# A change to a kernel

A Trainium2 kernel in Tile for eight cores. Each change is traced through the code before it is run; then its result is given, and at the end why.

## The inputs

From the reference program:

~~~python
kernel_name = 'mk_seq_preln_d1_jaxref_r8_45be99'
~~~

The reference program's inputs, by name, type and shape, before any split over the cores:

~~~text
L0_attn_x: bfloat16 [4, 512, 256]
L0_attn_Wq: bfloat16 [256, 2048]
L0_attn_Wk: bfloat16 [256, 512]
L0_attn_Wv: bfloat16 [256, 512]
L0_attn_Wo: bfloat16 [2048, 256]
L0_attn_gq: bfloat16 [128]
L0_attn_gk: bfloat16 [128]
L0_ffn_w_router: bfloat16 [8, 256]
L0_ffn_wg: bfloat16 [8, 640, 256]
L0_ffn_wu: bfloat16 [8, 640, 256]
L0_ffn_wd: bfloat16 [8, 256, 640]
L0_ffn_sg: bfloat16 [2, 640, 256]
L0_ffn_su: bfloat16 [2, 640, 256]
L0_ffn_sd: bfloat16 [2, 256, 640]
~~~

## The kernel

This version passes the check below.

~~~python
from concourse import bass, mybir
ACT = mybir.ActivationFunctionType
ALU = mybir.AluOpType
AX = mybir.AxisListType
BF = mybir.dt.bfloat16
FH = mybir.dt.float16
F32 = mybir.dt.float32
I32 = mybir.dt.int32
U32 = mybir.dt.uint32
REDO_AT = 4
NOSYNC = mybir.DependencyInfo(mybir.DependencyClass.NoSync, mybir.DependencyReason.DATA)
def input_shard_spec():
    return {"L0_attn_x": (("core_a", "core_b"), None, None)}
def kernel(tc, ins, outs):
    nc = tc.nc
    out = outs[0]
    x = ins["L0_attn_x"]
    Wq, Wk, Wv, Wo = (ins["L0_attn_" + n] for n in ("Wq", "Wk", "Wv", "Wo"))
    gq, gk = ins["L0_attn_gq"], ins["L0_attn_gk"]
    wr = ins["L0_ffn_w_router"]
    wg, wu, wd = ins["L0_ffn_wg"], ins["L0_ffn_wu"], ins["L0_ffn_wd"]
    sg, su, sd = ins["L0_ffn_sg"], ins["L0_ffn_su"], ins["L0_ffn_sd"]
    V, S, G, T = nc.vector, nc.scalar, nc.gpsimd, nc.tensor
    pid = nc.partition_id()
    par = pid % 2
    with tc.sbuf_pool(name="w", bufs=1) as wp, tc.sbuf_pool(name="aw", bufs=2) as aw, tc.psum_pool(name="ps", bufs=1) as ps:
        ap = wp
        S.preload_act_table_set("natural_log_exp_and_others")
        x_sb = ap.tile([128, 4, 256], BF, name="x_sb")
        xr = x[0].rearrange("(j p) h -> p j h", p=128)
        nc.sync.dma_start(out=x_sb[:, 0:2], in_=xr[:, 0:2])
        nc.sync.dma_start(out=x_sb[:, 2:4], in_=xr[:, 2:4])
        g_col = wp.tile([128, 2], BF, name="g_col")
        nc.gpsimd.dma_start(out=g_col[:, 0:1], in_=gq[:].rearrange("(p o) -> p o", o=1))
        nc.gpsimd.dma_start(out=g_col[:, 1:2], in_=gk[:].rearrange("(p o) -> p o", o=1))
        wk_sb = ap.tile([128, 2, 512], BF, name="wk_sb")
        wv_sb = ap.tile([128, 2, 512], BF, name="wv_sb")
        wq_sb = ap.tile([128, 2, 2048], BF, name="wq_sb", tag="t10")
        wo_sb = ap.tile([128, 16, 256], BF, name="wo_sb")
        nc.sync.dma_start(out=wk_sb[:], in_=Wk[:, :].rearrange("(k p) c -> p k c", p=128))
        wqr = Wq[:, :].rearrange("(k p) c -> p k c", p=128)
        for c in range(2):
            nc.sync.dma_start(out=wq_sb[:, :, c * 1024 : (c + 1) * 1024], in_=wqr[:, :, c * 1024 : (c + 1) * 1024])
        nc.sync.dma_start(out=wv_sb[:], in_=Wv[:, :].rearrange("(k p) c -> p k c", p=128))
        nc.sync.dma_start(out=wo_sb[:], in_=Wo[:, :].rearrange("(k p) c -> p k c", p=128))
        WgS = wp.tile([128, 2, 1280], BF, name="WgS")
        WuS = wp.tile([128, 2, 1280], BF, name="WuS")
        WdS = wp.tile([128, 5, 512], BF, name="WdS")
        Wg = wp.tile([128, 2, 5120], BF, name="Wg")
        Wu = wp.tile([128, 2, 5120], BF, name="Wu")
        Wd = wp.tile([128, 5, 2048], BF, name="Wd")
        def bank(nm, shape=(128, 512), dt=F32):
            return ps.tile(list(shape), dt, tag="S", bufs=3, name=nm)
        def obank(nm, shape=(128, 512), dt=F32):
            return ps.tile(list(shape), dt, tag="O", bufs=2, name=nm)
        def tbank(nm, shape=(128, 512), dt=FH):
            return ps.tile(list(shape), dt, tag="t", bufs=2, name=nm)
        wz = ap.tile([128, 512], BF, name="wz")
        V.memset(wz[:], 0.0)
        idh = wp.tile([128, 128], FH, name="idh")
        V.memset(idh[:], 0.0)
        G.affine_select(out=idh[:], in_=idh[:], pattern=[[-1, 128]], compare_op=ALU.not_equal, fill=1.0, base=0, channel_multiplier=1)
        eps5 = wp.tile([128, 1], F32, name="eps5")
        V.memset(eps5[:], 1e-5)
        eps6 = wp.tile([128, 1], F32, name="eps6")
        V.memset(eps6[:], 1e-6)
        eps6s = wp.tile([128, 1], F32, name="eps6s")
        V.memset(eps6s[:], 128e-6)
        vaug = ap.tile([128, 4, 4, 129], FH, name="vaug")
        V.memset(vaug[:, :, :, 128:129], 1.0)
        PTs = [[], []]
        for j in range(2):
            for b in range(2):
                pt = ap.tile([128, 4, 256 * (j + 1)], BF, name=f"pt{j}{b}", tag=f"pt{j}{b}")
                V.memset(pt[:, :, 256 * j + 128 : 256 * j + 192], 0.0)
                PTs[j].append(pt)
        ones_b = wp.tile([128, 128], BF, name="ones_b")
        V.memset(ones_b[:], 1.0)
        idf = wp.tile([128, 128], F32, name="idf")
        V.memset(idf[:], 0.0)
        warm = tbank("warm", dt=F32)
        for _ in range(9):
            T.matmul(warm[:], lhsT=wz[:, 0:128], rhs=wz[:], start=True, stop=True)
        og = wp.tile([128, 2], BF, name="og")
        V.memset(og[:, 0:1], 1.0)
        xhT = ap.tile([128, 2, 512], FH, name="xhT")
        xqT = ap.tile([128, 2, 256], FH, name="xqT")
        kT = ap.tile([128, 4, 512], FH, name="kT")
        sck = ap.tile([128, 16], F32, name="sck")
        qT = ap.tile([128, 16, 256], FH, name="qT", tag="t8")
        OT = ap.tile([128, 16, 256], FH, name="OT")
        x1 = wp.tile([128, 2, 256], F32, name="x1")
        def rsqrt(dst, src, eps, n):
            ln = S.activation(dst, src, ACT.Ln, bias=eps[:])
            S.activation(dst, dst, ACT.Exp, scale=-0.5)
            return ln
        st = ap.tile([128, 4, 6], F32, name="st")
        mv = ap.tile([128, 4, 2], F32, name="mv")
        rs = ap.tile([128, 4, 1], F32, name="rs")
        xh = ap.tile([128, 4, 256], FH, name="xh")
        for jj in range(2):
            for j in (2 * jj, 2 * jj + 1):
                V.bn_stats(st[:, j, :], x_sb[:, j, :])
                V.bn_aggr(mv[:, j, :], st[:, j, :])
            rsqrt(rs[:, 2 * jj : 2 * jj + 2, 0], mv[:, 2 * jj : 2 * jj + 2, 1], eps5, 2)
            for j in (2 * jj, 2 * jj + 1):
                V.tensor_scalar(xh[:, j, :], x_sb[:, j, :], mv[:, j, 0:1], rs[:, j, :], op0=ALU.subtract, op1=ALU.mult)
        for k in range(2):
            t = tbank("xt")
            for j in range(4):
                T.transpose(t[:, j * 128 : (j + 1) * 128], xh[:, j, k * 128 : (k + 1) * 128], idh[:])
            (S.copy if k else V.tensor_copy)(xhT[:, k, :], t[:])
        G.affine_select(out=idf[:], in_=idf[:], pattern=[[-1, 128]], compare_op=ALU.not_equal, fill=1.0, base=0, channel_multiplier=1)
        gg = wp.tile([128, 1], F32, name="gg")
        G.tensor_tensor(gg[:], g_col[:, 0:1], g_col[:, 1:2], op=ALU.mult)
        G.tensor_tensor(og[:, 1:2], gg[:], gg[:], op=ALU.mult)
        mask2 = wp.tile([128, 2, 64], BF, name="mask2")
        G.memset(mask2[:], 1.0)
        G.affine_select(out=mask2[:], in_=mask2[:], pattern=[[1, 2], [2, 64]], compare_op=ALU.is_ge, fill=0.0, base=0, channel_multiplier=-1)
        par2 = wp.tile([128, 2], F32, name="par2")
        G.memset(par2[:, 0:1], 0.0)
        G.memset(par2[:, 1:2], 1.0)
        V.tensor_copy(
            xqT[:].rearrange("p (k o) i -> p k o i", o=1),
            xhT[:].rearrange("p k (i two) -> p k two i", two=2)[:, :, bass.ds(par, 1), :],
        )
        ss = ps.tile([128, 16, 2], F32, tag="wo", bufs=1, name="ss")
        skr = ap.tile([128, 16], F32, name="skr")
        bnd = ap.tile([128, 16], F32, name="bnd")
        bad = ap.tile([128, 16], BF, name="bad")
        def proj_k(c):
            for kv in (2 * c, 2 * c + 1):
                kp = bank("kp")
                for k in range(2):
                    T.matmul(kp[:], lhsT=wk_sb[:, k, kv * 128 : (kv + 1) * 128], rhs=xhT[:, k, :], start=k == 0, stop=k == 1)
                ksq = aw.tile([128, 512], BF, name="ksq")
                S.activation(ksq[:], kp[:], ACT.Square)
                V.tensor_scalar(kT[:, kv, :], kp[:], gg[:], None, op0=ALU.mult)
                for kb in range(4):
                    T.matmul(ss[:, kv * 4 + kb, :], lhsT=ksq[:, kb * 128 : (kb + 1) * 128], rhs=og[:], start=True, stop=True)
            r = slice(8 * c, 8 * c + 8)
            rsqrt(skr[:, r], ss[:, r, 0], eps6s, 8)
            V.tensor_tensor(bnd[:, r], ss[:, r, 1], skr[:, r], op=ALU.mult)
            V.tensor_tensor(bnd[:, r], bnd[:, r], skr[:, r], op=ALU.mult)
            V.scalar_tensor_tensor(sck[:, r], bnd[:, r], 32.0, skr[:, r], op0=ALU.is_le, op1=ALU.mult)
            G.tensor_scalar(bad[:, r], bnd[:, r], 32.0, None, op0=ALU.is_gt)
        def proj_v(kb):
            vp = bank("vp")
            for k in range(2):
                T.matmul(vp[:], lhsT=xhT[:, k, kb * 128 : (kb + 1) * 128], rhs=wv_sb[:, k, :], start=k == 0, stop=k == 1)
            S.copy(vaug[:, kb, :, 0:128], vp[:].rearrange("p (kv d) -> p kv d", kv=4))
        def proj_q(j, g):
            qp = (obank if j == 0 and g < 2 else bank)("qp")
            for k in range(2):
                T.matmul(qp[:], lhsT=xqT[:, k, j * 128 : (j + 1) * 128], rhs=wq_sb[:, k, g * 512 : (g + 1) * 512], start=k == 0, stop=k == 1)
            qn = aw.tile([128, 4, 128], FH, name="qn")
            qs = aw.tile([128, 4, 1], F32, name="qs")
            junk = aw.tile([128, 128], BF, name="junk")
            for h in range(4):
                S.activation(junk[:], qp[:, h * 128 : (h + 1) * 128], ACT.Square, scale=128.0**-0.5, accum_out=qs[:, h, :])
            rsqrt(qs[:, :, 0], qs[:, :, 0], eps6, 4)
            V.tensor_tensor(qn[:], qp[:].rearrange("p (u d) -> p u d", d=128), qs[:].to_broadcast([128, 4, 128]), op=ALU.mult)
            t = tbank("qt")
            for h in range(4):
                T.transpose(t[:, h * 128 : (h + 1) * 128], qn[:, h, :], idh[:])
            V.tensor_copy(qT[:, 4 * g : 4 * g + 4, j * 128 : (j + 1) * 128], t[:].rearrange("p (h n) -> p h n", h=4))
        wo_ps = [None]
        wo_first = [None]
        def project_out(j, g, on):
            if wo_ps[0] is None:
                wo_ps[0] = ps.tile([128, 2, 256], F32, tag="wo", bufs=1, name="wo_ps")
            t = tbank("ot")
            for h in range(4):
                T.transpose(t[:, h * 128 : (h + 1) * 128], on[:, h, :], idh[:])
            V.tensor_copy(OT[:, 4 * g : 4 * g + 4, j * 128 : (j + 1) * 128], t[:].rearrange("p (h n) -> p h n", h=4))
            for h in range(4):
                m = T.matmul(wo_ps[0][:, j, :], lhsT=OT[:, 4 * g + h, j * 128 : (j + 1) * 128], rhs=wo_sb[:, 4 * g + h, :], start=wo_first[0] is None, stop=g == 3 and h == 3, skip_group_check=True)
                if wo_first[0] is None:
                    wo_first[0] = m
                else:
                    tc.add_manual_dep(m.ins, wo_first[0].ins.name, NOSYNC, reason="bank cleared first")
        def attention(j, g):
            PT = PTs[j][g % 2]
            for kb in range(2 * j + 2):
                half = kb == 2 * j + 1
                q0 = j * 128 + (64 if half else 0)
                n = 64 if half else 128
                off = kb * 128 + (64 if half else 0)
                sp = bank("sp")
                T.matmul(
                    sp[:, 0 : 4 * n].rearrange("p (h n) -> p h n", n=n),
                    lhsT=kT[:, g, kb * 128 : (kb + 1) * 128],
                    rhs=qT[:, 4 * g : 4 * g + 4, q0 : (j + 1) * 128],
                    start=True,
                    stop=True,
                )
                S.activation(PT[:, :, off : off + n], sp[:, 0 : 4 * n].rearrange("p (h n) -> p h n", n=n), ACT.Exp, scale=sck[:, g * 4 + kb : g * 4 + kb + 1])
                if kb >= 2 * j:
                    V.tensor_tensor(PT[:, :, off : off + 64], PT[:, :, off : off + 64], mask[:].rearrange("p (o i) -> p o i", o=1).to_broadcast([128, 4, 64]), op=ALU.mult)
            on = aw.tile([128, 4, 128], FH, name="on")
            for hp in range(2):
                op = obank("op", (128, 2, 129))
                for i in range(2):
                    for kb in range(2 * j + 2):
                        T.matmul(op[:, i, :], lhsT=PT[:, 2 * hp + i, kb * 128 : (kb + 1) * 128], rhs=vaug[:, kb, g, :], start=kb == 0, stop=kb == 2 * j + 1)
                rl = aw.tile([128, 2, 1], F32, name="rl")
                V.reciprocal(rl[:], op[:, :, 128:129])
                V.tensor_tensor(on[:, 2 * hp : 2 * hp + 2, :], op[:, :, 0:128], rl[:].to_broadcast([128, 2, 128]), op=ALU.mult)
            project_out(j, g, on)
        mask = wp.tile([128, 64], BF, name="mask")
        parc = wp.tile([128, 1], F32, name="parc")
        proj_k(0)
        proj_q(0, 0)
        G.tensor_copy(mask[:], mask2[:, bass.ds(par, 1), :].rearrange("p o i -> p (o i)"))
        G.tensor_copy(parc[:], par2[:, bass.ds(par, 1)])
        proj_v(0)
        proj_v(1)
        proj_q(0, 1)
        proj_k(1)
        idb = wp.tile([128, 128], BF, name="idb")
        G.tensor_copy(idb[:], idf[:])
        tri = wp.tile([128, 128], BF, name="tri")
        G.affine_select(out=tri[:], in_=ones_b[:], pattern=[[1, 128]], compare_op=ALU.is_gt, fill=0.0, base=0, channel_multiplier=-1)
        io8 = wp.tile([128, 8], U32, name="io8")
        G.iota(io8[:], pattern=[[1, 8]], base=0, channel_multiplier=0)
        io_i = wp.tile([128, 128], I32, name="io_i")
        G.iota(io_i[:], pattern=[[1, 128]], base=1, channel_multiplier=0)
        iota = wp.tile([128, 128], BF, name="iota")
        G.tensor_copy(iota[:], io_i[:])
        wr_sb = wp.tile([8, 256], BF, name="wr_sb")
        nc.gpsimd.dma_start(out=wr_sb[:], in_=wr[:, :])
        xo_sb = wp.tile([128, 2, 256], BF, name="xo_sb")
        nc.gpsimd.dma_start(
            out=xo_sb[:],
            in_=x[0].rearrange("(j p two) h -> two p j h", p=128, two=2)[bass.ds(par, 1)].rearrange("o p j h -> p (o j) h"),
        )
        nc.sync.dma_start_transpose(out=WgS[:], in_=sg[:, :, :].rearrange("e i h -> (e i) h"))
        nc.sync.dma_start_transpose(out=WuS[:], in_=su[:, :, :].rearrange("e i h -> (e i) h"))
        nc.sync.dma_start_transpose(out=WdS[:], in_=sd[:, :, :].rearrange("e h i -> (e h) i"))
        for e in range(0, 8, 2):
            nc.sync.dma_start_transpose(out=Wg[:, :, e * 640 : (e + 2) * 640], in_=wg[e : e + 2].rearrange("e i h -> (e i) h"))
            nc.sync.dma_start_transpose(out=Wu[:, :, e * 640 : (e + 2) * 640], in_=wu[e : e + 2].rearrange("e i h -> (e i) h"))
            nc.sync.dma_start_transpose(out=Wd[:, :, e * 256 : (e + 2) * 256], in_=wd[e : e + 2].rearrange("e h i -> (e h) i"))
        st2 = wp.tile([128, 2, 6], F32, name="st2")
        mv2 = wp.tile([128, 2, 2], F32, name="mv2")
        rs2 = wp.tile([128, 2, 1], F32, name="rs2")
        x2b = wp.tile([128, 2, 256], BF, name="x2b")
        x1T = wp.tile([128, 2, 256], F32, name="x1T")
        wsum = wp.tile([128, 8], F32, name="wsum")
        onf = wp.tile([128, 128], F32, name="onf")
        G.memset(onf[:], 1.0)
        x2Tb = wp.tile([128, 2, 256], BF, name="x2Tb")
        wrT = wp.tile([128, 2, 8], F32, name="wrT")
        neg = wp.tile([128, 2, 8], F32, name="neg")
        sc = wp.tile([128, 2, 8], F32, name="sc")
        top = wp.tile([128, 2, 8], F32, name="top")
        tix = wp.tile([128, 2, 8], U32, name="tix")
        hit = wp.tile([128, 2, 8, 2], F32, name="hit")
        mk = wp.tile([128, 2, 8], F32, name="mk")
        mkb = wp.tile([128, 2, 8], BF, name="mkb")
        den = wp.tile([128, 2, 1], F32, name="den")
        comb = wp.tile([128, 2, 8], BF, name="comb")
        combf = wp.tile([128, 2, 8], F32, name="combf")
        keep = wp.tile([128, 1], F32, name="keep")
        V.memset(keep[:], 1.0)
        pos = wp.tile([128, 2, 8], F32, name="pos")
        def router_weights():
            wrp = tbank("wrp", (128, 2, 8), BF)
            for k in range(2):
                T.transpose(wrp[:, k, :], wr_sb[:, k * 128 : (k + 1) * 128], idb[0:8, 0:8])
            V.tensor_copy(wrT[:], wrp[:])
            wsp = tbank("wsum_ps", (128, 8), F32)
            for k in range(2):
                T.matmul(wsp[:], lhsT=onf[:], rhs=wrT[:, k, :], start=k == 0, stop=k == 1)
            V.tensor_copy(wsum[:], wsp[:])
        def residual(j):
            V.tensor_tensor(x1[:, j, :], wo_ps[0][:, j, :], xo_sb[:, j, :], op=ALU.add)
        def norm2(j):
            tps = tbank("x1t", (128, 2, 128), F32)
            for k in range(2):
                T.transpose(tps[:, k, :], x1[:, j, k * 128 : (k + 1) * 128], idf[:])
            V.bn_stats(st2[:, j, :], x1[:, j, :])
            V.tensor_copy(x1T[:, :, j * 128 : (j + 1) * 128], tps[:])
            V.bn_aggr(mv2[:, j, :], st2[:, j, :])
            ln = rsqrt(rs2[:, j, :], mv2[:, j, 1:2], eps5, 1)
            V.tensor_scalar(x2b[:, j, :], x1[:, j, :], mv2[:, j, 0:1], rs2[:, j, :], op0=ALU.subtract, op1=ALU.mult)
            return ln
        def flip(j):
            tps = tbank("x2t", (128, 2, 128), BF)
            for k in range(2):
                T.transpose(tps[:, k, :], x2b[:, j, k * 128 : (k + 1) * 128], idb[:])
            S.copy(x2Tb[:, :, j * 128 : (j + 1) * 128], tps[:])
        def route(j):
            lg = tbank("lg", (128, 8), F32)
            for k in range(2):
                T.matmul(lg[:], lhsT=x1T[:, k, j * 128 : (j + 1) * 128], rhs=wrT[:, k, :], start=k == 0, stop=k == 1)
            V.scalar_tensor_tensor(neg[:, j, :], wsum[:], mv2[:, j, 0:1], lg[:], op0=ALU.mult, op1=ALU.subtract)
            V.tensor_scalar(neg[:, j, :], neg[:, j, :], rs2[:, j, :], 86.0, op0=ALU.mult, op1=ALU.min)
            ex = S.activation(sc[:, j, :], neg[:, j, :], ACT.Exp)
            V.tensor_scalar(sc[:, j, :], sc[:, j, :], 1.0, None, op0=ALU.add)
            V.reciprocal(sc[:, j, :], sc[:, j, :])
            V.max(top[:, j, :], sc[:, j, :])
            V.max_index(tix[:, j, :], top[:, j, :], sc[:, j, :])
            V.tensor_tensor(
                hit[:, j],
                tix[:, j, 0:2].rearrange("p (o i) -> p o i", o=1).to_broadcast([128, 8, 2]),
                io8[:].rearrange("p (e o) -> p e o", o=1).to_broadcast([128, 8, 2]),
                op=ALU.is_equal,
            )
            V.tensor_tensor(mkb[:, j, :], hit[:, j, :, 0], hit[:, j, :, 1], op=ALU.add)
            V.tensor_tensor(mk[:, j, :], hit[:, j, :, 0], hit[:, j, :, 1], op=ALU.add)
            pp = tbank("pp", (128, 8), F32)
            T.matmul(pp[:], lhsT=tri[:], rhs=mkb[:, j, :], start=True, stop=j == 0)
            if j:
                T.matmul(pp[:], lhsT=ones_b[:], rhs=mkb[:, 0, :], start=False, stop=True)
            V.scalar_tensor_tensor(pos[:, j, :], pp[:], 1.0, mk[:, j, :], op0=ALU.add, op1=ALU.mult)
            V.tensor_tensor(den[:, j, :], top[:, j, 0:1], top[:, j, 1:2], op=ALU.add)
            V.reciprocal(den[:, j, :], den[:, j, :])
            V.scalar_tensor_tensor(combf[:, j, :], sc[:, j, :], den[:, j, :], mk[:, j, :], op0=ALU.mult, op1=ALU.mult)
            V.tensor_copy(comb[:, j, :], combf[:, j, :])
            return ex
        attention(0, 0)
        proj_q(0, 2)
        attention(0, 1)
        proj_q(0, 3)
        proj_q(1, 0)
        attention(0, 2)
        proj_v(2)
        proj_q(1, 1)
        attention(0, 3)
        proj_v(3)
        proj_q(1, 2)
        router_weights()
        residual(0)
        norm2(0)
        flip(0)
        attention(1, 0)
        proj_q(1, 3)
        route(0)
        attention(1, 1)
        attention(1, 2)
        attention(1, 3)
        acc = ps.tile([128, 2, 256], F32, tag="wo", bufs=1, name="acc")
        first = [None]
        def accum(j, lhsT, rhs, stop=False):
            m = T.matmul(acc[:, j, :], lhsT=lhsT, rhs=rhs, start=first[0] is None, stop=stop, skip_group_check=True)
            if first[0] is None:
                first[0] = m
            else:
                tc.add_manual_dep(m.ins, first[0].ins.name, NOSYNC, reason="bank cleared first")
            return m
        silus = []
        def glu(dst, n, jobs):
            gp = bank("gp")
            up = obank("up")
            for i, (wgs, wus, rhs) in enumerate(jobs):
                for k in range(2):
                    T.matmul(gp[:, i * n : (i + 1) * n], lhsT=wgs[k], rhs=rhs[k], start=k == 0, stop=k == 1)
            for i, (wgs, wus, rhs) in enumerate(jobs):
                for k in range(2):
                    T.matmul(up[:, i * n : (i + 1) * n], lhsT=wus[k], rhs=rhs[k], start=k == 0, stop=k == 1)
            m = len(jobs) * n
            gs = aw.tile([128, 512], BF, name="gs", bufs=3)
            silus.append(S.activation(gs[:, 0:m], gp[:, 0:m], ACT.Silu))
            V.tensor_tensor(dst, gs[:, 0:m], up[:, 0:m], op=ALU.mult)
        aS = wp.tile([128, 2, 10, 128], BF, name="aS")
        def shared(j):
            for c in range(0, 10, 4):
                jobs = []
                its = range(c, min(c + 4, 10))
                for it in its:
                    sl = slice(it * 128, (it + 1) * 128)
                    jobs.append(([WgS[:, k, sl] for k in range(2)], [WuS[:, k, sl] for k in range(2)], [x2Tb[:, k, j * 128 : (j + 1) * 128] for k in range(2)]))
                glu(aS[:, j, c : its[-1] + 1, :].rearrange("p a b -> p (a b)"), 128, jobs)
            for it in range(10):
                e, i = divmod(it, 5)
                accum(j, aS[:, j, it, :], WdS[:, i, e * 256 : (e + 1) * 256])
        Gm = wp.tile([128, 2, 8, 128], BF, name="Gm", tag="pt11")
        ws = wp.tile([128, 8], F32, name="ws")
        GT = wp.tile([128, 8, 2, 128], BF, name="GT", tag="pt10")
        xe = [wp.tile([128, 1024], BF, name=f"xe{k}", tag=f"pt0{k}") for k in range(2)]
        aR = wp.tile([128, 40, 128], BF, name="aR", tag="t10")
        def select(j):
            for e in range(8):
                (G if e % 2 else V).tensor_scalar(Gm[:, j, e, :], iota[:], pos[:, j, e : e + 1], None, op0=ALU.is_equal)
        def after(later, earlier):
            tc.add_manual_dep(later.ins, earlier.ins.name, NOSYNC, reason="fewer table switches")
        with tc.high_priority():
            residual(1)
            ln1 = norm2(1)
            ex1 = route(1)
        silus.clear()
        shared(0)
        back_to_ln = S.preload_act_table_set("natural_log_exp_and_others")
        after(back_to_ln, silus[-1])
        after(ln1, back_to_ln)
        silus.clear()
        flip(1)
        shared(1)
        after(silus[0], ex1)
        select(0)
        with tc.high_priority():
            select(1)
        nbad = tbank("nbad", (128, 24), F32)
        T.matmul(nbad[:, 0:16], lhsT=ones_b[:], rhs=bad[:], start=True, stop=True)
        for j in range(2):
            T.matmul(nbad[:, 16:24], lhsT=ones_b[:], rhs=mkb[:, j, :], start=j == 0, stop=j == 1)
        many = wp.tile([128, 8], F32, name="many")
        nb1 = wp.tile([128, 2], F32, name="nb1")
        nbi = wp.tile([128, 1], I32, name="nbi")
        V.tensor_scalar(many[:], nbad[:, 16:24], 128.0, None, op0=ALU.is_gt)
        V.tensor_reduce(nb1[:, 0:1], nbad[:, 0:16], axis=AX.X, op=ALU.max)
        V.tensor_reduce(nb1[:, 1:2], many[:], axis=AX.X, op=ALU.max)
        V.tensor_tensor(nbi[:], nb1[:, 0:1], nb1[:, 1:2], op=ALU.add)
        for hf in range(2):
            for k in range(2):
                xp = tbank("xp", dt=F32)
                for j in range(2):
                    T.matmul(xp[:], lhsT=x2b[:, j, k * 128 : (k + 1) * 128], rhs=Gm[:, j, hf * 4 : hf * 4 + 4, :].rearrange("p e s -> p (e s)"), start=j == 0, stop=j == 1)
                (S.copy if k else V.tensor_copy)(xe[k][:, hf * 512 : (hf + 1) * 512], xp[:])
        def weights():
            wsp = tbank("wsp", (128, 8), F32)
            for e in range(8):
                for j in range(2):
                    T.matmul(wsp[:, e : e + 1], lhsT=Gm[:, j, e, :], rhs=comb[:, j, e : e + 1], start=j == 0, stop=j == 1)
            V.tensor_copy(ws[:], wsp[:])
        def back(hf):
            gtp = tbank("gtp", (128, 4, 2, 128), BF)
            for e in range(4):
                for j in range(2):
                    T.transpose(gtp[:, e, j, :], Gm[:, j, hf * 4 + e, :], idb[:])
            (S.copy if hf else V.tensor_copy)(GT[:, hf * 4 : hf * 4 + 4], gtp[:])
        def down(e):
            yp = tbank("yp", (128, 256), F32)
            for i in range(5):
                T.matmul(yp[:], lhsT=aR[:, e * 5 + i, :], rhs=Wd[:, i, e * 256 : (e + 1) * 256], start=i == 0, stop=i == 4)
            ysb = aw.tile([128, 256], BF, name="ysb")
            S.activation(ysb[:], yp[:], ACT.Copy, scale=ws[:, e : e + 1])
            for j in range(2):
                accum(j, GT[:, e, j, :], ysb[:], stop=e == 7)
        def redo_all():
            cb = aw.tile([128, 2, 512], F32, name="cb", bufs=1)
            dg = aw.tile([128, 4, 128], F32, name="dg", bufs=1)
            kr = aw.tile([128, 512], F32, name="kr", bufs=1)
            sr = aw.tile([128, 512], F32, name="sr", bufs=1)
            pr = aw.tile([128, 512], BF, name="pr", bufs=1)
            prT = aw.tile([128, 512], BF, name="prT", bufs=1)
            mx = aw.tile([128, 1], F32, name="mx", bufs=1)
            lx = aw.tile([128, 1], F32, name="lx", bufs=1)
            o1 = aw.tile([128, 128], FH, name="o1", bufs=1)
            oT = aw.tile([128, 128], FH, name="oT", bufs=1)
            V.memset(keep[:], 0.0)
            for j in range(2):
                G.iota(cb[:, j, :], pattern=[[1, 512]], base=-256 * j, channel_multiplier=-2, allow_small_or_imprecise_dtypes=True)
                V.tensor_scalar(cb[:, j, :], cb[:, j, :], parc[:], -1e30, op0=ALU.is_gt, op1=ALU.mult)
            V.tensor_copy(x1[:], xo_sb[:])
            with tc.For_i(0, 16) as i:
                g = i // 4
                sk4 = skr[:, bass.ds(g * 4, 4)]
                V.tensor_tensor(dg[:], idf[:].rearrange("p (o n) -> p o n", o=1).to_broadcast([128, 4, 128]), sk4.rearrange("p (b o) -> p b o", o=1).to_broadcast([128, 4, 128]), op=ALU.mult)
                krp = obank("krp")
                T.matmul(krp[:], lhsT=onf[:], rhs=dg[:].rearrange("p b n -> p (b n)"), start=True, stop=True)
                V.tensor_copy(kr[:], krp[:])
                for j in range(2):
                    s_ps = bank("s_ps")
                    T.matmul(s_ps[:], lhsT=qT[:, bass.ds(i, 1), j * 128 : (j + 1) * 128].rearrange("p o n -> p (o n)"), rhs=kT[:, bass.ds(g, 1), :].rearrange("p o n -> p (o n)"), start=True, stop=True)
                    V.tensor_tensor(sr[:], s_ps[:], kr[:], op=ALU.mult)
                    V.tensor_tensor(sr[:], sr[:], cb[:, j, :], op=ALU.add)
                    V.tensor_reduce(mx[:], sr[:], axis=AX.X, op=ALU.max)
                    V.tensor_scalar(mx[:], mx[:], -1.0, None, op0=ALU.mult)
                    S.activation(pr[:], sr[:], ACT.Exp, bias=mx[:], accum_out=lx[:])
                    V.reciprocal(lx[:], lx[:])
                    pt = tbank("pt", dt=BF)
                    for kb in range(4):
                        T.transpose(pt[:, kb * 128 : (kb + 1) * 128], pr[:, kb * 128 : (kb + 1) * 128], idb[:])
                    V.tensor_copy(prT[:], pt[:])
                    o = obank("o", (128, 128))
                    for kb in range(4):
                        T.matmul(o[:], lhsT=prT[:, kb * 128 : (kb + 1) * 128], rhs=vaug[:, kb, bass.ds(g, 1), 0:128].rearrange("p o d -> p (o d)"), start=kb == 0, stop=kb == 3)
                    V.tensor_scalar(o1[:], o[:], lx[:], None, op0=ALU.mult)
                    ot = tbank("ot", (128, 128))
                    T.transpose(ot[:], o1[:], idh[:])
                    S.copy(oT[:], ot[:])
                    wp_ = bank("wo1", (128, 256))
                    T.matmul(wp_[:], lhsT=oT[:], rhs=wo_sb[:, bass.ds(i, 1), :].rearrange("p o n -> p (o n)"), start=True, stop=True)
                    V.tensor_tensor(x1[:, j, :], x1[:, j, :], wp_[:], op=ALU.add)
            for j in range(2):
                norm2(j)
                flip(j)
                route(j)
            po = aw.tile([128, 2, 16], F32, name="po", bufs=1)
            for s in range(2):
                V.tensor_scalar(po[:, :, s * 8 : s * 8 + 8], pos[:], -128.0 * s, None, op0=ALU.add)
            a1 = aw.tile([128, 5, 256], BF, name="a1", bufs=1)
            g1 = aw.tile([128, 256], BF, name="g1", bufs=1)
            def half_glu(dst, wg_, wu_, rhs, n):
                gp = bank("gp1", (128, 256))
                up = obank("up1", (128, 256))
                for k in range(2):
                    T.matmul(gp[:, 0:n], lhsT=wg_(k), rhs=rhs(k), start=k == 0, stop=k == 1)
                for k in range(2):
                    T.matmul(up[:, 0:n], lhsT=wu_(k), rhs=rhs(k), start=k == 0, stop=k == 1)
                S.activation(g1[:, 0:n], gp[:, 0:n], ACT.Silu)
                V.tensor_tensor(dst, g1[:, 0:n], up[:, 0:n], op=ALU.mult)
            with tc.For_i(0, 10) as it:
                half_glu(a1[:, 0, :], lambda k: WgS[:, k, bass.ds(it * 128, 128)], lambda k: WuS[:, k, bass.ds(it * 128, 128)], lambda k: x2Tb[:, k, :], 256)
                for j in range(2):
                    y1 = tbank("y1", (128, 256), F32)
                    T.matmul(y1[:], lhsT=a1[:, 0, j * 128 : (j + 1) * 128], rhs=WdS[:, bass.ds(it % 5, 1), bass.ds(it // 5 * 256, 256)].rearrange("p o n -> p (o n)"), start=True, stop=True)
                    V.tensor_tensor(x1[:, j, :], x1[:, j, :], y1[:], op=ALU.add)
            oh = aw.tile([128, 2, 128], BF, name="oh", bufs=1)
            ohT = aw.tile([128, 2, 128], BF, name="ohT", bufs=1)
            xq = aw.tile([128, 2, 128], BF, name="xq", bufs=1)
            y2 = aw.tile([128, 256], BF, name="y2", bufs=1)
            with tc.For_i(0, 16) as u:
                e = u % 8
                for j in range(2):
                    V.tensor_scalar(oh[:, j, :], iota[:], po[:, j, bass.ds(u, 1)], None, op0=ALU.is_equal)
                xp = obank("xp1", (128, 2, 128))
                for k in range(2):
                    for j in range(2):
                        T.matmul(xp[:, k, :], lhsT=x2b[:, j, k * 128 : (k + 1) * 128], rhs=oh[:, j, :], start=j == 0, stop=j == 1)
                V.tensor_copy(xq[:], xp[:])
                yd = tbank("yd", (128, 256), F32)
                for it in range(5):
                    sl = bass.ds(e * 640 + it * 128, 128)
                    half_glu(a1[:, it, 0:128], lambda k: Wg[:, k, sl], lambda k: Wu[:, k, sl], lambda k: xq[:, k, :], 128)
                    T.matmul(yd[:], lhsT=a1[:, it, 0:128], rhs=Wd[:, it, bass.ds(e * 256, 256)], start=it == 0, stop=it == 4)
                S.copy(y2[:], yd[:])
                for j in range(2):
                    V.tensor_scalar(oh[:, j, :], oh[:, j, :], combf[:, j, bass.ds(e, 1)], None, op0=ALU.mult)
                ohp = tbank("ohp", (128, 2, 128), BF)
                for j in range(2):
                    T.transpose(ohp[:, j, :], oh[:, j, :], idb[:])
                V.tensor_copy(ohT[:], ohp[:])
                for j in range(2):
                    y1 = bank("y1", (128, 256))
                    T.matmul(y1[:], lhsT=ohT[:, j, :], rhs=y2[:], start=True, stop=True)
                    V.tensor_tensor(x1[:, j, :], x1[:, j, :], y1[:], op=ALU.add)
        done = 0
        for c in range(10):
            jobs = []
            for it in range(4 * c, 4 * c + 4):
                e = it // 5
                sl = slice(it * 128, (it + 1) * 128)
                jobs.append(([Wg[:, k, sl] for k in range(2)], [Wu[:, k, sl] for k in range(2)], [xe[k][:, e * 128 : (e + 1) * 128] for k in range(2)]))
            glu(aR[:, 4 * c : 4 * c + 4, :].rearrange("p a b -> p (a b)"), 128, jobs)
            if c in (0, 1):
                back(c)
            if c == 0:
                weights()
            while (done + 1) * 5 <= 4 * c + 4 - 4:
                down(done)
                done += 1
            if c == REDO_AT:
                redo = nc.values_load(nbi[0:1, 0:1], min_val=0, max_val=1024)
                with tc.If(redo != 0, preferred_fallthrough_block=False):
                    redo_all()
        while done < 8:
            down(done)
            done += 1
        ob = wp.tile([128, 2, 256], BF, name="ob")
        for j in range(2):
            V.scalar_tensor_tensor(ob[:, j, :], acc[:, j, :], keep[:], x1[:, j, :], op0=ALU.mult, op1=ALU.add)
        every = wp.tile([128, 8, 512], BF, name="every", tag="t8")
        with tc.collective(replica_groups=[list(range(8))], shared_outs=[every[:]], sems=1) as cc:
            (recv,) = cc.sems
            inc = cc.remote_dma_broadcast_einops(every[:], ob[:].rearrange("p a b -> p (a b)"), remote_sem=recv, repeat="R p f -> S p R f")
            cc.wait_inc(recv, inc, acquire=[every[:]])
        for r in range(8):
            b, two = divmod(r, 2)
            (nc.sync if r % 2 else nc.scalar).dma_start(
                out=out[b].rearrange("(j p two) h -> two p j h", p=128, two=2)[two],
                in_=every[:, r].rearrange("p (j h) -> p j h", j=2),
            )
~~~

## The check

Each version is built for the chip and then run in the instruction-level simulator with its race detector on. The run must end, and the outputs must be finite and agree with the reference within bounds. A version can fail by a data race, a semaphore race, a deadlock, NaN or inf, wrong values, a read of memory that it has not written, or a refusal by the build. The simulator fills memory that was never written with NaN and refuses most reads of bytes that still belong to an earlier tile. Tile gives a tile its slot at its first write; tiles of one tag take their slots in the order in which the code first writes them, while other ready work may be reordered; a deadlock over slots is found when the kernel is built.

## Change 1, to the kernel above

~~~diff
--- before.py
+++ after.py
@@ -350,15 +350,22 @@
                 tc.add_manual_dep(m.ins, first[0].ins.name, NOSYNC, reason="bank cleared first")
             return m
         silus = []
-        def glu(dst, n, jobs):
+        def glu(dst, n, jobs, exs=None):
+            def mm(out_, k, ws_, rhs, i):
+                o = out_[:, i * n : (i + 1) * n]
+                if exs:
+                    m = T.matmul(filled(o, exs[i]), lhsT=ws_[k], rhs=filled(rhs[k], exs[i]), start=k == 0, stop=k == 1)
+                    after(m, sized)
+                else:
+                    T.matmul(o, lhsT=ws_[k], rhs=rhs[k], start=k == 0, stop=k == 1)
             gp = bank("gp")
             up = obank("up")
             for i, (wgs, wus, rhs) in enumerate(jobs):
                 for k in range(2):
-                    T.matmul(gp[:, i * n : (i + 1) * n], lhsT=wgs[k], rhs=rhs[k], start=k == 0, stop=k == 1)
+                    mm(gp, k, wgs, rhs, i)
             for i, (wgs, wus, rhs) in enumerate(jobs):
                 for k in range(2):
-                    T.matmul(up[:, i * n : (i + 1) * n], lhsT=wus[k], rhs=rhs[k], start=k == 0, stop=k == 1)
+                    mm(up, k, wus, rhs, i)
             m = len(jobs) * n
             gs = aw.tile([128, 512], BF, name="gs", bufs=3)
             silus.append(S.activation(gs[:, 0:m], gp[:, 0:m], ACT.Silu))
@@ -384,7 +391,7 @@
             for e in range(8):
                 (G if e % 2 else V).tensor_scalar(Gm[:, j, e, :], iota[:], pos[:, j, e : e + 1], None, op0=ALU.is_equal)
         def after(later, earlier):
-            tc.add_manual_dep(later.ins, earlier.ins.name, NOSYNC, reason="fewer table switches")
+            tc.add_manual_dep(later.ins, earlier.ins.name, NOSYNC, reason="order on one engine")
         with tc.high_priority():
             residual(1)
             ln1 = norm2(1)
@@ -399,24 +406,39 @@
         shared(1)
         after(silus[0], ex1)
         select(0)
+        ncl = wp.tile([128, 8], I32, name="ncl")
         with tc.high_priority():
+            cnt = tbank("cnt", (128, 8), F32)
+            for j in range(2):
+                T.matmul(cnt[:], lhsT=ones_b[:], rhs=mkb[:, j, :], start=j == 0, stop=j == 1)
+            V.tensor_scalar(ncl[:], cnt[:], 1.0, 128.0, op0=ALU.max, op1=ALU.min)
             select(1)
-        nbad = tbank("nbad", (128, 24), F32)
+            _, ns = nc.values_load_multi_w_load_instructions(
+                ncl[0:1, :], engines=[mybir.EngineType.PE], min_val=1, max_val=128,
+                skip_runtime_bounds_check_because="clamped to 1 .. 128 just above",
+            )
+            shapes = [T.shape_register(e) for e in range(8)]
+            T.move_shape(shapes[0:4], [[(1, n)] for n in ns[0:4]])
+            sized = T.move_shape(shapes[4:8], [[(1, n)] for n in ns[4:8]])
+        def filled(operand, e):
+            return operand.shape_from_register(shapes[e])
+        nbad = tbank("nbad", (128, 16), F32)
         T.matmul(nbad[:, 0:16], lhsT=ones_b[:], rhs=bad[:], start=True, stop=True)
-        for j in range(2):
-            T.matmul(nbad[:, 16:24], lhsT=ones_b[:], rhs=mkb[:, j, :], start=j == 0, stop=j == 1)
         many = wp.tile([128, 8], F32, name="many")
         nb1 = wp.tile([128, 2], F32, name="nb1")
         nbi = wp.tile([128, 1], I32, name="nbi")
-        V.tensor_scalar(many[:], nbad[:, 16:24], 128.0, None, op0=ALU.is_gt)
+        V.tensor_scalar(many[:], cnt[:], 128.0, None, op0=ALU.is_gt)
         V.tensor_reduce(nb1[:, 0:1], nbad[:, 0:16], axis=AX.X, op=ALU.max)
         V.tensor_reduce(nb1[:, 1:2], many[:], axis=AX.X, op=ALU.max)
         V.tensor_tensor(nbi[:], nb1[:, 0:1], nb1[:, 1:2], op=ALU.add)
         for hf in range(2):
             for k in range(2):
                 xp = tbank("xp", dt=F32)
-                for j in range(2):
-                    T.matmul(xp[:], lhsT=x2b[:, j, k * 128 : (k + 1) * 128], rhs=Gm[:, j, hf * 4 : hf * 4 + 4, :].rearrange("p e s -> p (e s)"), start=j == 0, stop=j == 1)
+                for i in range(4):
+                    e = hf * 4 + i
+                    for j in range(2):
+                        m = T.matmul(filled(xp[:, i * 128 : (i + 1) * 128], e), lhsT=x2b[:, j, k * 128 : (k + 1) * 128], rhs=filled(Gm[:, j, e, :], e), start=j == 0, stop=j == 1)
+                        after(m, sized)
                 (S.copy if k else V.tensor_copy)(xe[k][:, hf * 512 : (hf + 1) * 512], xp[:])
         def weights():
             wsp = tbank("wsp", (128, 8), F32)
@@ -544,7 +566,7 @@
                 e = it // 5
                 sl = slice(it * 128, (it + 1) * 128)
                 jobs.append(([Wg[:, k, sl] for k in range(2)], [Wu[:, k, sl] for k in range(2)], [xe[k][:, e * 128 : (e + 1) * 128] for k in range(2)]))
-            glu(aR[:, 4 * c : 4 * c + 4, :].rearrange("p a b -> p (a b)"), 128, jobs)
+            glu(aR[:, 4 * c : 4 * c + 4, :].rearrange("p a b -> p (a b)"), 128, jobs, [it // 5 for it in range(4 * c, 4 * c + 4)])
             if c in (0, 1):
                 back(c)
             if c == 0:
~~~

### Trace

**Step 1. The hunks.**
- `glu` gains `exs`. With it, each matmul writes `filled(o, exs[i])` and reads `filled(rhs[k], exs[i])`, ordered after `sized`. It touches the PSUM tags "S" (gp) and "O" (up).
- `after` gets a new reason string only.
- New `ncl` is [128, 8] I32 in SBUF. New `cnt` is a tag "t" bank with the token count per expert. Eight values are loaded on PE, followed by eight shape registers and two `move_shape` calls. `nbad` shrinks to 16 columns, and `many` reads `cnt`.
- The `xp` gather splits from one 512-column product per j into four experts, each with a register-sized column count.
- The routed `glu` call passes `[it // 5 ...]`.

**Step 2. Names and binding.**
Is `after`, `sized` or `filled` used before it exists? `shared(0)` and `shared(1)` call `glu` without `exs`, so `if exs:` takes the old branch. The first call with `exs` is in the loop `for c in range(10)`, after all three are bound. For c = 0, `exs` is [0, 0, 0, 0], a non-empty list, so the branch is taken. For c = 4 the its are 16..19 and `exs` is [3, 3, 3, 3]. For c = 9 it is [7, 7, 7, 7]. Indices stay in 0..7.

**Step 3. The count.**
`cnt` sums `mkb` over j = 0 and 1 through `ones_b`, so every partition holds the tokens per expert. This is what the old `nbad[:, 16:24]` held. `V.tensor_scalar(ncl[:], cnt[:], 1.0, 128.0, op0=ALU.max, op1=ALU.min)` takes one PSUM input and writes SBUF int32, which VectorE may do. The counts are small integers, so they are exact. With 256 tokens and two choices each, the eight counts total 512 and average 64. All eight reach 128 only if the total is at least 1024, which is impossible. Hence some expert has n < 128 for any input.

**Step 4. Slots of tag "t".**
There are two slots. First writes run `cnt`, `nbad`, then the four `xp`. `cnt` is last read by `many` and `nbad` by the `tensor_reduce`; neither waits on an `xp`. The first `xp` waits for the release of `cnt`, and the second for that of `nbad`. No slot cycle appears.

**Step 5. Shape registers.**
`after(m, sized)` names only the second `move_shape`, the one for experts 4..7. Could a matmul of expert 0 precede the first move? Both moves are on PE and the first is traced earlier; how the builder tracks a shape register is not printed, and neither is how many a PE may hold. The Trainium skill does not say whether a matmul operand may take its count from one. This stays open, and no fault is rested on it.

**Step 6. PSUM bits in the split `xp`.**
Does the `start` of expert i + 1 spoil expert i? Each expert's two matmuls, j = 0 with `start=True` and j = 1 with `stop`, are adjacent in the code. The Trainium skill's PSUM page states that `first_mm` clears the bits of the whole 2 KiB bank and leaves the data. Expert 1's start therefore clears expert 0's bits after expert 0's sum is complete, provided the written order holds. The sums in columns 0..n−1 survive. The same order (i outside, k inside) holds in `glu`.

**Step 7. What is written in `xp`, and what is read.**
Take hf = 0, k = 0 and an expert with n = 64. Matmul i writes `filled(xp[:, i * 128 : (i + 1) * 128], e)`, so i = 0 writes columns 0..63, i = 1 starts at column 128, and so on. Columns 64..127 of the first expert's quarter get no write. Then comes `(S.copy if k else V.tensor_copy)(xe[k][:, hf * 512 : (hf + 1) * 512], xp[:])`, which reads all 512 columns. Who wrote columns 64..127 under `xp`? The old code did, with one full 512-column product in which the zero columns of `Gm` gave zeros. The new code has no memset of `xp`, and a `start` clears bits, not data. Nothing closes the question.

**Step 8. What those bytes hold.**
Columns 64..127 of fp32 are bytes 256..511 of the bank. `cnt` wrote bytes 0..31 and `nbad` bytes 0..63. The bytes beyond come from older tag "t" tiles such as `x1t` (1 KiB), `x2t` or `qt`. They belong to an earlier tile, which the simulator refuses to have read through the new one. The upper half is worse: most "t" tiles are 512 fp16 or 256 fp32 columns, 1 KiB. Only `warm`, with 512 fp32 columns, fills the bank, and it occupies one slot. Bytes 1024..2047 of the other slot may never have been written before an `xp` and would be NaN.

**Step 9. Would the garbage be harmless if it were read?**
For slots past the count, `Gm` has zero columns, so `ws` is 0 there and `GT` has zero rows. Finite leftovers in `aR` would be scaled to 0 in `down` and never reach `acc`. That appears to be the design's reasoning. It covers values only. It neither makes the read one of written bytes nor survives NaN, since NaN times 0 is NaN.

**Step 10. The same pattern in `glu`.**
With n = 64, the matmuls for gp and up fill 64 of each 128 columns. `S.activation(gs[:, 0:m], gp[:, 0:m], ACT.Silu)` with m = 512 reads all of them, and `V.tensor_tensor(dst, gs[:, 0:m], up[:, 0:m], op=ALU.mult)` reads all of up. Tags "S" and "O" last held `shared`'s gp and up, so those columns again belong to earlier tiles. The trip c = 9 for expert 7 behaves alike unless its count is at least 128.

**Step 11. The redo block.**
`redo_all` uses fixed shapes and does not touch the shape registers. The trips c = 5..9 after the `If` still use `shapes`, and nothing printed rewrites them. `many` keeps its meaning, because it reads the unclamped `cnt`.

**Step 12. Weighing.**
The counts make some n < 128 on any input, so the first copies out of `xp` must cover columns that no matmul of that tile wrote. This holds on every schedule and comes before the reads in the routed `glu`. NaN is a possible later effect. A builder refusal of the shape-register operands is possible, but no printed line supports it. The forecast is a refused read of bytes that still belong to an earlier tile, or were never written, at an `xp` copy.

Verdict before the run: it reads memory that it has not written, or goes out of bounds (chance of passing: 8 in 100).

### Result

The version read memory that it had not written, or went out of bounds.

~~~text
concourse.bass_interp.WorkerFailure: Worker process crashed during simulation: 1 (exit code 1), 2 (exit code 1), 3 (exit code 1), 4 (exit code 1), 5 (exit code 1), 6 (exit code 1), 7 (exit code 1), 8 (exit code 1)
Worker 1 raised RuntimeError: Attempt to read data for psum tensor xp_1119 (id: 104) accessed memory that's potentially conflicting with
- warm_159 (line 57, id: 1)
- ot_872 (line 57, id: 83)
- x2t_987 (line 57, 
~~~

## Trying a fix

Steps 7 and 8 found it: xp_1119 (id 104) is an xp, and warm_159, ot_872 and x2t_987 are earlier tag "t" tiles; the list is cut. Zeros must fill xp, and step 10's gp and up, before the sized products. Step 6's order also needs edges, or so it is assumed here.

~~~diff
--- before.py
+++ after.py
@@ -361,4 +361,7 @@
             gp = bank("gp")
             up = obank("up")
+            if exs:
+                V.memset(gp[:], 0.0)
+                V.memset(up[:], 0.0)
             for i, (wgs, wus, rhs) in enumerate(jobs):
                 for k in range(2):
@@ -432,12 +435,15 @@
         V.tensor_reduce(nb1[:, 1:2], many[:], axis=AX.X, op=ALU.max)
         V.tensor_tensor(nbi[:], nb1[:, 0:1], nb1[:, 1:2], op=ALU.add)
+        held = sized
         for hf in range(2):
             for k in range(2):
                 xp = tbank("xp", dt=F32)
+                V.memset(xp[:], 0.0)
                 for i in range(4):
                     e = hf * 4 + i
                     for j in range(2):
                         m = T.matmul(filled(xp[:, i * 128 : (i + 1) * 128], e), lhsT=x2b[:, j, k * 128 : (k + 1) * 128], rhs=filled(Gm[:, j, e, :], e), start=j == 0, stop=j == 1)
-                        after(m, sized)
+                        after(m, held)
+                        held = m
                 (S.copy if k else V.tensor_copy)(xe[k][:, hf * 512 : (hf + 1) * 512], xp[:])
         def weights():
~~~

Each memset writes all 512 fp32 columns of its own tile, so the full-width copies, Silu and product read written zeros past the count. A start clears bits and leaves those zeros. No space is added, and the first writes keep their order within each tag. The new edges run in code order, so they form no cycle. What remains is how dependencies and the later trips treat the register-sized operands, which this first failure may have hidden. Chance of passing: 72 in 100.

The patched version passed the check.

The run confirms that memsets of `xp`, `gp` and `up` cure the refused read; the patched version was not run on a chip. They give up nothing of the register-sized products, but each product now waits for a full-width VectorE write. "Step 6's order also needs edges" is not shown by any run: the `held` chain was never tested alone, and it also orders products in different `xp` banks. Routed `glu` got no such chain.

## Why change 1 failed

The rule that decides is the check's own: the simulator refuses most reads that cover bytes that still belong to an earlier tile, the full-width copies out of `xp` among them. A fresh tile of a tag owns only what has been written through it, and `start` adds no columns to that. Before the change one product per `j` wrote all 512 columns of `xp`, and the zero columns of `Gm` put zeros past the count.

On a chip the outcome of the failing version is unclear: finite leftovers are scaled to 0, but the Trainium skill's PSUM page says that data persists from earlier kernels, and NaN times 0 stays NaN (not run).

The trace in hindsight. The verdict before the run was right. Step 7 decided it, and the sum in step 3 makes some gap certain.

Step 8 has one false line, "Only `warm`, with 512 fp32 columns, fills the bank": `xp` (512 fp32) and `gtp` (4 x 2 x 128 bf16, 2 KiB) fill it too, though later. Before the first `xp` only `warm` does.

Step 12's "the first copies out of `xp` must cover" goes slightly too far: if experts 0 to 3 took at least 128 tokens each, only the copies of hf = 1 would have gaps. Some `xp` copy fails on any input.

Step 10's second fault, the full-width Silu and multiply in `glu`, was not reached by the failing run. The patched version mends it together with the first, so no run shows it alone.

Step 5's doubt is settled as far as this: the failing build reached simulation, and the patched version passes with the shape registers kept.

To carry over. When a change lets a register shrink what matmuls write into a PSUM tile, check that every later full-width read covers only columns that this same tile has had written. A fresh pool tile has none until something fills it, such as a memset ahead of the sized matmuls.
